# A change to a kernel

A Trainium2 kernel in raw Bass. Each change is traced through the code before it is run; then its result is given, and at the end why.

## The inputs

From the reference program:

~~~python
kernel_name = 'mk_seq_postln_d1_jaxref_r4_906d6c'
~~~

The reference program's inputs, by name, type and shape:

~~~text
L0_attn_x: float32 [8, 512, 256]
L0_attn_W_in: float32 [256, 768]
L0_attn_b_in: float32 [768]
L0_attn_short_w: float32 [768, 3]
L0_attn_short_b: float32 [768]
L0_attn_W1: float32 [3, 64]
L0_attn_b1: float32 [64]
L0_attn_f1: float32 [64]
L0_attn_W2: float32 [64, 64]
L0_attn_b2: float32 [64]
L0_attn_f2: float32 [64]
L0_attn_W3: float32 [64, 256]
L0_attn_b3: float32 [256]
L0_attn_filter_bias: float32 [256]
L0_attn_W_out: float32 [256, 256]
L0_attn_b_out: float32 [256]
L0_ffn_gate_w: float32 [16, 256]
L0_ffn_w1: float32 [16, 128, 256]
L0_ffn_w3: float32 [16, 128, 256]
L0_ffn_w2: float32 [16, 256, 128]
L0_ffn_sw1: float32 [128, 256]
L0_ffn_sw3: float32 [128, 256]
L0_ffn_sw2: float32 [256, 128]
~~~

## The kernel

This version passes the check below. Parts that the changes do not touch are left out, as marked.

~~~python
from contextlib import ExitStack
import numpy as np
import concourse.bass as bass
from concourse import mybir
F32 = mybir.dt.float32
F32R = mybir.dt.float32r
I32 = mybir.dt.int32
U32 = mybir.dt.uint32
ALU = mybir.AluOpType
ACT = mybir.ActivationFunctionType
AXX = mybir.AxisListType.X
P = 128
B, L, D = 8, 512, 256
TT = L // P
DC = D // P
UC = 3 * DC
NF = L // 2 // P
HF = 64
E, TOPK, HID = 16, 4, 128
PARTS = TOPK + 1
NTOK = B * L
ROW = D + 2
UNROLL = 8
AT_H, AT_A, AT_Y = 2, 4, 5
PAIRS = UNROLL // 2
RING = 2 * UNROLL
# ... lines 27 to 33 left out
TFULL = (CUTS[0] * L * TOPK - E * (P - 1)) // P // UNROLL
GTILE = [CUTS[1] * L * TOPK // P // UNROLL * UNROLL]
GTILE.append(NTILE - GTILE[0])
SPARE = NTILE - B * L * TOPK // P
REGION = B * L + P
NROWS = E * REGION + SPARE * P
SEG = NCLASS * E
W13, W2 = E * DC * 2 * HID, E * D
# ... lines 42 to 47 stand in the diff
PI2_HI, PI2_MID, PI2_LO = 6.28125, 0.0019350051879882812, 3.019916050561733e-07
PI_MAX = 3.1415925
def shape_constants():
# ... lines 51 to 83 left out
def after(eng, sem, value):
    if not isinstance(value, int) or value > 0:
        eng.wait_ge(sem, value)
# ... lines 87 to 90 left out
def build(nc, io, out):
    ctx = ExitStack()
    with ctx:
        def sb(name, shape, dt=F32):
            return ctx.enter_context(nc.sbuf_tensor(name, shape, dt))
        def sem(name):
            return ctx.enter_context(nc.semaphore(name))
        rows_d = nc.dram_tensor("expert_rows", [NROWS, ROW], F32, kind="Internal").ap()
        parts_d = nc.dram_tensor("token_parts", [NTOK * PARTS + NPAD, D], F32, kind="Internal").ap()
        w_out = sb("w_out", [P, DC, D])
# ... lines 101 to 106 stand in the diff
        fpar = sb("fpar", [HF, 4])
        bout = sb("bout", [P, D])
        ident = sb("ident", [P, P])
# ... lines 110 to 113 left out
        dest = sb("dest", [P, TT * TOPK], I32)
# ... lines 115 to 131 left out
        row = sb("row", [P, TT, TOPK, ROW])
        x1T = sb("x1T", [P, DC, L])
# ... lines 134 to 146 left out
        aT = sb("aT", [P, L])
# ... lines 148 to 168 left out
        tab_row = bout[0:1, 0:NTILE].bitcast(I32)
        tab_e = sb("tab_e", [1, 2 * AT_Y + NTILE + 2 * UNROLL], I32)
        pad_row = sb("pad_row", [1, E], I32)
# ... lines 172 to 180 stand in the diff
            w_in_lo = ab_("w_in_lo", [P, DC, 3 * D], F32R)
            xT_hi = ab_("xT_hi", [P, DC, L], F32R)
            xT = as_read("xT", [P, DC, L])
            xT_lo = ab_("xT_lo", [P, DC, L], F32R)
            spec = ab_("spec", [P, NF, 2, 2 * D])
            even = ab_("even", [P, NF, 2 * D])
            V = ab_("V", [P, 2, 2 * D])
# ... lines 188 to 218 stand in the diff
                             "ld_ffn", "ld_moe", "ld_route", "ld_dump"))
        ld_xT, ld_xhi, pool_xlo = sem("ld_xT"), sem("ld_xhi"), sem("pool_xlo")
        first_hi, first_lo = sem("first_hi"), sem("first_lo")
        ld_xtok = sem("ld_xtok")
        ln_bn, ln_mv, ln_var, ln_sd, ln_rstd, ln_nmr = (
            sem(n) for n in ("ln_bn", "ln_mv", "ln_var", "ln_sd", "ln_rstd", "ln_nmr"))
        k_mm, k_arg, k_sin, k_filt, k_fwd, k_even, k_sum, zeroed = (
            sem(n) for n in ("k_mm", "k_arg", "k_sin", "k_filt", "k_fwd", "k_even", "k_sum", "zeroed"))
        pe_u, pe_fwd, pe_y, pe_x1T, pe_gate, pe_h, pe_zT, pe_o, pe_sh, pe_rank = (
            sem(n) for n in ("pe_u", "pe_fwd", "pe_y", "pe_x1T", "pe_gate", "pe_h", "pe_zT", "pe_o",
                             "pe_sh", "pe_rank"))
        act_u, act_s, act_even, act_x1T, act_exp, act_silu, act_zT, act_x1, act_row = (
            sem(n) for n in ("act_u", "act_s", "act_even", "act_x1T", "act_exp", "act_silu", "act_zT", "act_x1", "act_row"))
        dve_V, dve_mul, dve_prod, dve_Y, dve_conv, dve_z, dve_y, dve_lg, dve_aT, dve_top, dve_r, dve_acc, dve_slot, dve_row = (
            sem(n) for n in ("dve_V", "dve_mul", "dve_prod", "dve_Y", "dve_conv", "dve_z", "dve_y", "dve_lg", "dve_aT", "dve_top",
                             "dve_r", "dve_acc", "dve_slot", "dve_row"))
        pool_xb, pool_conv, pool_seen, dve_seen = (sem(n) for n in ("pool_xb", "pool_conv", "pool_seen", "dve_seen"))
        act_tap = sem("act_tap")
        scattered = sem("scattered")
        stored = [sem(f"stored{q}") for q in range(2)]
        cut_made, tabled, padded, tab_made, tab_ready = sem("cut_made"), sem("tabled"), sem("padded"), sem("tab_made"), sem("tab_ready")
        ld_xt = [sem(f"ld_xt{q}") for q in range(RING)]
        t_xT, t_h, t_aT, t_y = (sem(n) for n in ("t_xT", "t_h", "t_aT", "t_y"))
# ... lines 242 to 248 stand in the diff
        end_mv, end_var, end_root, end_nmr = (sem(n) for n in ("end_mv", "end_var", "end_root", "end_nmr"))
        end_ld = [sem(f"end_ld{t}") for t in range(TT)]
        pe_sum, act_sum = sem("pe_sum"), sem("act_sum")
        ARG_N, TOP_N, SLOT_N = 7, 2 * TT + 4, 5
        TAB_AT = ((0, 3, 7, 11), (17, 22, 26, 30))
        ZEROED = 8 + UC
        BATCH_ROWS = 16 * TT * TOPK
# ... lines 256 to 288 left out
        def has_next(i):
            return not (isinstance(i, int) and i >= B - 1)
        def two_next(i):
            return not (isinstance(i, int) and i >= B - 2)
        def is_end(i):
            return isinstance(i, int) and i == B - 1
        def has_this(i):
            return not (isinstance(i, int) and i == B)
        def x1_bank(i, c):
            return c if is_end(i) else 6 + c
# ... lines 299 to 305 stand in the diff
                    turn(g, j, q, h, *b)
                    if b:
                        last(*b, 2 * j)
# ... lines 309 to 340 left out
        def _(sp):
# ... lines 342 to 371 left out
            def body(i, q, h):
# ... lines 373 to 376 left out
                if isinstance(i, int) and i == LAST_B + 1:
# ... lines 378 to 381 left out
                    for n in range(NPART):
                        sp.dma_start(w13_lo[:, n * PART:(n + 1) * PART].bitcast(F32).rearrange("p (e c n) -> p e c n", e=k, c=DC),
                                     io["w13"][n * k:(n + 1) * k].rearrange("e (c p) n -> p e c n", p=P)).then_inc(ld_w13[n], 16)
                    sp.wait_ge(pe_fwd, 2 * NF * B)
                    sp.wait_ge(dve_Y, 2 * NF * B)
                    sp.dma_start(w2_lo[:, :].bitcast(F32).rearrange("p (e d) -> p e d", e=E),
                                 io["w2"].rearrange("e h d -> h e d")).then_inc(ld_w2, 16)
                    table_row(0)
                if has_next(i):
                    sp.wait_ge(dve_r, 2 * (i + 1))
# ... lines 392 to 396 left out
            sp.wait_ge(scattered, BATCH_ROWS * CUTS[0])
            sp.wait_ge(tab_ready, 32)
            sp.wait_ge(dve_r, 2 * B)
            first_row, pad_at, calls = [], [], []
            def turn(g, j, q, h, *b):
                if not back(g, j, q, h, 0):
                    return
                if j == 0:
                    if isinstance(g, int) and g == TFULL:
                        sp.wait_ge(scattered, BATCH_ROWS * B)
                        sp.wait_ge(padded, 16 * E)
                        sp.wait_ge(tab_ready, 64)
                    calls.append(g)
                    first_row[:] = load_several(sp, tab_row[0:1, bass.ds(g * UNROLL, UNROLL)], UNROLL,
                                                f"row{len(calls)}", NROWS - P)
                after(sp, t_a, 2 * (g * PAIRS + j + 1) - RING)
                for u in (2 * j, 2 * j + 1):
                    sp.dma_start(xt[:, q * UNROLL + u, :], rows_d[bass.ds(first_row[u], P), :]).then_inc(ld_xt[q * UNROLL + u], 16)
                if isinstance(g, int) and 3 <= g < 3 + SPREAD:
# ... lines 416 to 459 left out
        def _(pool):
# ... lines 461 to 485 left out
            def body(i, q, h):
                if is0(i):
                    pool.dma_start(w13_hi[:, :].rearrange("p (e c n) -> p e c n", e=E, c=DC),
                                   io["w13"].rearrange("e (c p) n -> p e c n", p=P)).then_inc(ld_moe, 16)
                    pool.dma_start(w2_hi[:, :].rearrange("p (e d) -> p e d", e=E),
                                   io["w2"].rearrange("e h d -> h e d")).then_inc(ld_moe, 16)
# ... lines 492 to 499 left out
                if not is0(i):
                    pool.wait_ge(dve_slot, SLOT_N * i)
                    pool.wait_ge(dve_row, 3 * i)
                    late = isinstance(i, int) and i >= B - 1
# ... lines 504 to 506 left out
                    for n in range(TT * TOPK):
                        if late and n % TOPK == 0:
                            pool.wait_ge(act_row, TT * (i - 1) + n // TOPK + 1)
                        scatter(n, 1 - q, row_of(i - 1))
            def scatter(n, q, src):
                pool.indirect_dma_start(
                    out=rows_d, out_offset=bass.IndirectOffsetOnAxis(ap=slot[q][:, n:n + 1], axis=0),
                    in_=src[:, n // TOPK, n % TOPK, :], in_offset=None).then_inc(scattered, 16)
            batches(pool, body, 3, B - 3)
            def turn(g, j, q, h, *b):
                pair = back(g, j, q, h, AT_Y)
                if pair:
                    _, v, q_, _, k = pair
                    pool.wait_ge(t_goes, k + 1)
                    pool.wait_ge(t_yc, k + 1)
                    pool.sem_inc(pool_seen, 1)
                    for u in (2 * v, 2 * v + 1):
                        pool.indirect_dma_start(
                            out=parts_d,
                            out_offset=bass.IndirectOffsetOnAxis(ap=goes[:, q_ * UNROLL + u:q_ * UNROLL + u + 1].bitcast(U32), axis=0),
                            in_=ty[:, u, :], in_offset=None
# ... lines 528 to 544 left out
        def _(pe_e):
            te_ = nc.tensor
            def forward(f, src, done, i=0):
                for s in range(2):
# ... lines 549 to 551 left out
                    for part in range(2):
                        for t in range(2):
                            mm = te_.matmul(ps[:, part * D:(part + 1) * D],
# ... lines 555 to 557 left out
            def project_u(i, pieces=range(UC)):
                for n in pieces:
# ... lines 560 to 570 left out
                    for c in range(DC):
                        for part, (w, x) in enumerate(((w_in_hi, xT_hi), (w_in_lo, xT_hi), (w_in_hi, xT_lo))):
                            mm = te_.matmul(bank[n % 2][:, :], w[:, c, m * P:(m + 1) * P], x[:, c, :],
                                            start=(c == 0 and part == 0), stop=(c == DC - 1 and part == 2))
                    mm.then_inc(pe_u, 1)
            def first_piece(m):
                for part, (w, x) in enumerate(((w_in_hi, xT_hi), (w_in_lo, xT_hi), (w_in_hi, xT_lo))):
                    pe_e.wait_ge(first_lo if part else first_hi, (2 + DC, DC, DC + 1)[part])
                    for c in range(DC):
                        mm = te_.matmul(bank[0][:, :], w[:, c, m * P:(m + 1) * P], x[:, c, :],
                                        start=(c + part == 0), stop=(c == DC - 1 and part == 2))
                mm.then_inc(pe_u, 1)
            def transpose_z(i):
# ... lines 584 to 587 left out
                for t in range(TT):
                    at = t // 2 + (t % 2) * 2 * P
                    for c in range(DC):
                        mm = te_.transpose(bank[zT_bank(i) + t // 2][:, (t % 2) * D + c * P:(t % 2) * D + (c + 1) * P],
# ... lines 592 to 594 left out
            def project_out(i):
                pe_e.wait_ge(dve_y, DC * (i + 1))
                for t in range(TT):
                    for c in range(DC):
                        mm = te_.matmul(bank[4 + t // 2][:, (t % 2) * D:(t % 2 + 1) * D],
# ... lines 600 to 608 left out
            te_.matmul(bank[5][0:HF, :], fw2, h1T, start=True, stop=True).then_inc(k_mm, 1)
# ... lines 610 to 613 left out
            for t in range(TT):
                at = t // 2 + (t % 2) * 2 * P
                mm = te_.matmul(bank[2 + t // 2][:, (t % 2) * D:(t % 2 + 1) * D], h2T[:, at:at + 2 * P - 1:2],
                                fw3, start=True, stop=True)
                if t % 2:
                    mm.then_inc(k_mm, 1)
# ... lines 620 to 630 left out
            def body(i, q, h):
                if has_this(i):
                    pe_e.wait_ge(act_zT, 2 * (i + 1))
                    after(pe_e, dve_aT, i - 1)
                    for f in range(NF):
                        if is0(i):
                            pe_e.wait_ge(k_sum, 2 * (f + 1))
# ... lines 638 to 643 stand in the diff
                        gates(i)
                if has_this(i):
                    after(pe_e, dve_r, 2 * i)
                    for f in range(NF):
                        pe_e.wait_ge(dve_Y, 2 * (NF * i + f + 1))
                        for c in range(DC):
                            for s in range(2):
                                for part in range(2):
                                    mm = te_.matmul(bank[4 + c][:, s * 2 * P:(s + 1) * 2 * P],
                                                    Y[:, f, s, part * D + c * P:part * D + (c + 1) * P],
                                                    inv[:, part * NF + f, s * 2 * P:(s + 1) * 2 * P],
                                                    start=(f + s + part == 0), stop=(f == NF - 1 and s + part == 2))
                            if f == NF - 1:
                                mm.then_inc(pe_y, 1)
                if is_end(i):
                    ranks(i, 6)
                    project_out(i)
# ... lines 661 to 669 stand in the diff
                if has_next(i):
                    transpose_z(i + 1)
                if has_this(i) and not is_end(i):
                    project_out(i)
# ... lines 674 to 679 stand in the diff
                    pe_e.wait_ge(dve_acc, 2 * (i - 1))
                elif has_this(i):
                    pe_e.wait_ge(dve_V, 2 * NF * (i + 1))
                else:
                    pe_e.wait_ge(dve_slot, SLOT_N * (i - 1))
                for c in range(DC):
                    for t in range(TT):
                        mm = te_.transpose(bank[x1_bank(i, c)][:, t * P:(t + 1) * P],
                                           x1[1 - q][:, t, c * P:(c + 1) * P], ident[:, :])
                    mm.then_inc(pe_x1T, 1)
            def gates(i, to=0):
                pe_e.wait_ge(act_x1T, 2 * i)
                if has_next(i):
                    pe_e.wait_ge(act_u, UC * (i + 2))
                    after(pe_e, dve_acc, 2 * (i - 1))
                for t in range(TT):
                    for c in range(DC):
                        mm = te_.matmul(bank[to][:, t * E:(t + 1) * E], x1T[:, c, t * P:(t + 1) * P],
                                        gate[:, c, :], start=(c == 0), stop=(c == DC - 1))
                mm.then_inc(pe_gate, 1)
# ... lines 700 to 713 stand in the diff
            def ranks(i, to):
                pe_e.wait_ge(dve_top, TOP_N * i)
                if has_next(i):
                    pe_e.wait_ge(act_zT, 2 * (i + 2))
                for s in range(TT + 1):
                    at = TT - s
                    mm = te_.matmul(bank[to][:, 0:(TT + 1) * E], (ones if s else tri)[:, :],
                                    maskp[:, at:at + TT + 1, :].rearrange("p t e -> p (t e)"),
                                    start=(s == 0), stop=(s == TT))
                mm.then_inc(pe_rank, 1)
# ... lines 724 to 730 stand in the diff
                te_.matmul(ps, x_hi, w_lo, start=False, stop=False)
                return te_.matmul(ps, x_lo, w_hi, start=False, stop=last)
            expert, calls, summed = [], [], []
            def load_experts(g):
                calls.append(g)
                n = 2 * (PAIRS - AT_H + AT_Y)
                expert[:] = load_several(pe_e, tab_e[0:1, bass.ds(g * UNROLL, n)], n, f"expert{len(calls)}", E - 1)
            def turn(g, j, q, h, *b):
# ... lines 739 to 741 left out
                if pair:
                    _, v, _, _, k = pair
                    if isinstance(k, int) and k == 0:
                        pe_e.wait_ge(dve_slot, SLOT_N * B)
# ... lines 746 to 748 left out
                    for a in range(2):
                        mm = te_.transpose(bank[4 + v % 2][:, a * P:(a + 1) * P], ta[:, v % 2, a, :], ident[:, :])
                    mm.then_inc(t_aT, 1)
                pair = back(g, j, q, h, AT_H)
# ... lines 753 to 760 stand in the diff
                        for c in range(DC):
                            at = bass.ds(e * (DC * 2 * HID) + c * 2 * HID, 2 * HID)
                            mm = products((w13_hi[:, at], w13_lo[:, at]),
# ... lines 764 to 774 stand in the diff
                        for c in range(DC):
                            mm = te_.transpose(bank[j % 2][:, (a * DC + c) * P:(a * DC + c + 1) * P], xt[:, at, c * P:(c + 1) * P],
                                               ident[:, :])
                    mm.then_inc(t_xT, 1)
                pair = back(g, j, q, h, AT_Y)
                if pair:
                    _, v, _, _, k = pair
                    if isinstance(k, int) and k == 0:
                        pe_e.wait_ge(dve_acc, 2 * B)
                    pe_e.wait_ge(t_alo, k + 1)
                    for a in range(2):
                        at = bass.ds(expert[2 * j + a] * D, D)
                        mm = products((w2_hi[:, at], w2_lo[:, at]), (taT_hi[:, v % 2, a, :], taT_lo[:, v % 2, a, :]),
                                      bank[6 + v % 2][:, a * D:(a + 1) * D], True, True)
                    mm.then_inc(t_y, 1)
# ... lines 790 to 792 left out
            def sum_one(b, t):
# ... lines 794 to 802 left out
                for k in range(PARTS):
                    mm = te_.matmul(bank[4 + t // 2][:, 0:D], ident[:, :], part[k], start=(k == 0), stop=(k == PARTS - 1))
                mm.then_inc(pe_sum, 1)
# ... lines 806 to 814 left out
        def _(act):
            sc = nc.scalar
# ... lines 817 to 829 left out
            def short_conv(i, q):
                def first_tap(n):
# ... lines 832 to 840 left out
                    sc.activation(dst, up[n][:, 0:L], ACT.Identity, bias=s_b[:, m:m + 1],
                                  scale=tap(0, m)).then_inc(act_s, 1)
# ... lines 843 to 855 left out
            def x0_taps(i):
# ... lines 857 to 860 left out
                for n in range(VC, UC):
                    act.wait_ge(act_tap, 2 * DC * i + n - VC + 1)
                    sc.activation(up[n][:, 2:], up[n][:, 2:], ACT.Identity, scale=tap(2, ORDER[n])).then_inc(act_tap, 1)
            def store_acc(i, q):
                act.wait_ge(dve_acc, 2 * (i + 1))
                sc.dma_start(parts_d[bass.ds(i * L * PARTS, L * PARTS), :].rearrange("(t p k) d -> p t k d", p=P, k=PARTS)[:, :, TOPK, :],
                             acc[:, :, :]).then_inc(stored[q], 16)
            def copy_zT(i):
                after(act, pe_fwd, 2 * NF * i)
                for h in range(2):
                    act.wait_ge(pe_zT, 2 * i + h + 1)
                    sc.copy(zt[:, 2 * h:2 * h + 2, :].rearrange("p t d -> p (t d)"), bank[zT_bank(i) + h][:, :]).then_inc(act_zT, 1)
            def copy_even(n, f, src, done):
                act.wait_ge(src, 2 * (NF * n + f) + 1)
                after(act, dve_V, 2 * (NF * (n - 1) + f + 1))
                sc.copy(even[:, f, :], bank[SUMS[f][0]][:, :]).then_inc(done, 1)
# ... lines 877 to 881 left out
            def body(i, q, h):
                if has_this(i):
                    copy_even(i, 0, pe_fwd, act_even)
                if not is0(i):
                    act.wait_ge(ln_nmr, i)
                    after(act, dve_acc, 2 * (i - 2))
                    for t in range(TT):
                        sc.activation(x1[1 - q][:, t, :], r[:, t, :], ACT.Identity, bias=nmr[:, t:t + 1],
                                      scale=rstd[:, t:t + 1]).then_inc(act_x1, 1)
                if has_this(i):
                    copy_even(i, 1, pe_fwd, act_even)
                if has_this(i) and not (is0(i) or is1(i)):
# ... lines 894 to 920 stand in the diff
                    fill_rows(i - 1, 1 - q)
# ... lines 922 to 936 stand in the diff
            def turn(g, j, q, h, *b):
                pair = back(g, j, q, h, AT_A)
                if pair:
                    _, v, _, _, k = pair
                    act.wait_ge(t_aT, k + 1)
                    sc.copy(taT_hi[:, v % 2, :, :].rearrange("p a t -> p (a t)"), bank[4 + v % 2][:, 0:2 * P]).then_inc(t_ahi, 1)
                pair = back(g, j, q, h, AT_H)
                if pair:
                    _, v, _, _, k = pair
                    act.wait_ge(t_h, k + 1)
                    sc.activation(tsl[:, v % 2, :, :], bank[2 + v % 2][:, :].rearrange("p (a n) -> p a n", a=2)[:, :, 0:HID],
                                  ACT.Silu).then_inc(t_sl, 1)
                if b and j == 1:
                    copy_sum(b[0], b[1], 1)
                pair = back(g, j, q, h, 0)
                if pair:
# ... lines 953 to 958 stand in the diff
                    sc.copy(goes[:, at:at + 2], xt[:, at:at + 2, D + 1].bitcast(I32)).then_inc(t_goes, 1)
                pair = back(g, j, q, h, AT_Y)
                if pair:
                    g_, v, _, _, k = pair
                    act.wait_ge(t_y, k + 1)
                    for u in (2 * v, 2 * v + 1):
                        after(act, res_out[u], 16 * g_)
                    sc.copy(ty[:, 2 * v:2 * v + 2, :].rearrange("p a d -> p (a d)"), bank[6 + v % 2][:, :]).then_inc(t_yc, 1)
            def copy_sum(b, q, t):
                act.wait_ge(pe_sum, pe_sums(b, t))
                sc.copy(s1[q][:, t, :], bank[4 + t // 2][:, 0:D]).then_inc(act_sum, 1)
            def finish(b, q, h, half):
# ... lines 971 to 973 left out
                for t in range(half * END_HALF, (half + 1) * END_HALF):
                    sc.activation(ob[q][:, t, :], s1[q][:, t, :], ACT.Identity, bias=nmr[:, t:t + 1],
                                  scale=rstd[:, t:t + 1]).then_inc(act_x1, 1)
            def store(b, q):
                act.wait_ge(act_x1, TT * (B + b + 1))
                sc.dma_start(out[bass.ds(b, 1)].rearrange("o (t p) d -> p (o t) d", p=P), ob[q]).then_inc(stored[q], 16)
# ... lines 980 to 988 left out
            def end():
# ... lines 990 to 997 left out
                for n in range(END_HALF):
                    sc.activation(ob[q][:, n, :], s1[q][:, n, :], ACT.Identity, bias=nmr[:, n:n + 1],
                                  scale=rstd[:, n:n + 1]).then_inc(act_x1, 1)
# ... lines 1001 to 1004 left out
                sc.activation(ob[q][:, t, :], s1[q][:, t, :], ACT.Identity, bias=nmr[:, t:t + 1],
                              scale=rstd[:, t:t + 1]).then_inc(act_x1, 1)
            tiles(act, turn, 2, None, last, end)
        @block.vector
        def _(dve):
# ... lines 1010 to 1097 left out
            def product(i, f):
# ... lines 1099 to 1107 left out
                ve.tensor_tensor(prodA[:, :, :], V[:, :, :], spec[:, f, :, :], ALU.mult).then_inc(dve_mul, 1)
                ve.tensor_tensor(split(prodB[:, :, :]), split(V[:, :, :]), split(spec[:, f, :, :])[:, :, ::-1, :],
                                 ALU.mult).then_inc(dve_mul, 1)
# ... lines 1111 to 1118 left out
            def body(i, q, h):
# ... lines 1120 to 1128 left out
                if is_end(i):
                    top(i)
                if has_this(i):
                    after(dve, pe_o, 2 * i)
                    for c in range(DC):
                        dve.wait_ge(pe_y, DC * i + c + 1)
                        dve.wait_ge(pool_conv, 2 * DC * (i + 1))
                        ve.scalar_tensor_tensor(yx[:, c, :].rearrange("p (m s) -> p m s", s=2),
                                                bank[4 + c][:, :].rearrange("p (s m) -> p m s", s=2), f_bias[:, c:c + 1],
                                                x0[q][:, c, :].rearrange("p (m s) -> p m s", s=2),
# ... lines 1139 to 1168 stand in the diff
                    top(i)
                    gated(i)
                residual(i)
                if not is0(i):
                    add_shared(i, q, h)
                norm_scales(i)
                if not is0(i):
                    slots(i, q, h, 6)
                    end_rows(i - 1)
            def low13(n):
                if n % (PART // LOW) == 0:
                    dve.wait_ge(ld_w13[n // (PART // LOW)], 16)
                at = slice(n * LOW, (n + 1) * LOW)
                ve.tensor_tensor(w13_lo[:, at], w13_lo[:, at].bitcast(F32), w13_hi[:, at].bitcast(F32),
                                 ALU.subtract).then_inc(lo_made, 1)
            def low2(n):
                if n == 0:
                    dve.wait_ge(ld_w2, 16)
                at = slice(n * LOW, (n + 1) * LOW)
                ve.tensor_tensor(w2_lo[:, at], w2_lo[:, at].bitcast(F32), w2_hi[:, at].bitcast(F32),
                                 ALU.subtract).then_inc(lo_made, 1)
            def logits(i, at=0):
                lgt = bank[at][:, 0:TT * E].rearrange("p (t e) -> p t e", e=E)
                dve.wait_ge(pe_gate, i)
                ve.tensor_reduce(out=lmax[:, :], in_=lgt, axis=AXX, op=ALU.max).then_inc(dve_lg, 1)
                dve.wait_ge(dve_lg, 2 * i - 1)
                ve.tensor_tensor(lg[:, :, :], lgt, lmax[:, :].unsqueeze(2).broadcast_to([P, TT, E]),
                                 ALU.subtract).then_inc(dve_lg, 1)
            def top(i):
                n0 = TOP_N * (i - 1)
                dve.wait_ge(act_exp, i)
                dve.sem_inc(dve_seen, 1)
                for t in range(TT):
                    ve.max(m8[:, t, :], ex[:, t, :]).then_inc(dve_top, 1)
                dve.wait_ge(dve_top, n0 + TT)
                ve.tensor_reduce(out=den[:, :], in_=m8[:, :, 0:TOPK], axis=AXX, op=ALU.add).then_inc(dve_top, 1)
                for t in range(TT):
                    ve.max_index(i8[:, t, :], m8[:, t, :], ex[:, t, :]).then_inc(dve_top, 1)
                dve.wait_ge(dve_top, n0 + 2 * TT + 1)
                ve.reciprocal(rden[:, :], den[:, :]).then_inc(dve_top, 1)
                ve.tensor_tensor(onehot[:, :, :, :],
                                 eidx[:, :].unsqueeze(1).unsqueeze(1).broadcast_to([P, TT, TOPK, E]),
                                 i8[:, :, 0:TOPK].unsqueeze(3).broadcast_to([P, TT, TOPK, E]),
                                 ALU.is_equal).then_inc(dve_top, 1)
                dve.wait_ge(dve_top, n0 + 2 * TT + 3)
                after(dve, pe_rank, i - 1)
                ve.tensor_reduce(out=maskp[:, TT:2 * TT, :], in_=onehot[:, :, :, :].rearrange("p t k e -> p t e k"),
# ... lines 1216 to 1222 stand in the diff
                    dve.wait_ge(pe_sh, 2 * (i - 1) + a + 1)
                    ve.tensor_tensor(acc[:, 2 * a:2 * a + 2, :], bank[at + a][:, :].rearrange("p (t d) -> p t d", d=D),
                                     x1[1 - q][:, 2 * a:2 * a + 2, :], ALU.add).then_inc(dve_acc, 1)
            def slots(i, q, h, at):
                n0 = SLOT_N * (i - 1)
                rank = bank[at][:, 0:(TT + 1) * E].rearrange("p (t e) -> p t e", e=E)
                dve.wait_ge(pe_rank, i)
                ve.tensor_tensor(slot_e[:, :, :], rank[:, 0:TT, :], base[:, :].unsqueeze(1).broadcast_to([P, TT, E]),
                                 ALU.add).then_inc(dve_slot, 1)
                dve.wait_ge(dve_slot, n0 + 1)
                ve.tensor_tensor(base[:, :], base[:, :], rank[:, TT, :], ALU.add).then_inc(dve_slot, 1)
                ve.tensor_tensor(onehot[:, :, :, :], onehot[:, :, :, :],
                                 slot_e[:, :, :].unsqueeze(2).broadcast_to([P, TT, TOPK, E]), ALU.mult).then_inc(dve_slot, 1)
                dve.wait_ge(dve_slot, n0 + 3)
                ve.tensor_reduce(out=slot_f[:, :], in_=onehot[:, :, :, :].rearrange("p t k e -> p (t k) e"),
                                 axis=AXX, op=ALU.add).then_inc(dve_slot, 1)
                dve.wait_ge(dve_slot, n0 + 4)
                ve.tensor_copy(slot[1 - q][:, :], slot_f[:, :]).then_inc(dve_slot, 1)
                if not isinstance(i, int) and q == 0:
                    ve.tensor_copy(cuts[:, 0:2, :], cuts[:, 2:3, :].broadcast_to([P, 2, E])).then_inc(cut_made, 1)
                    dve.wait_ge(cut_made, 2 * h - 3)
                    dve.wait_ge(dve_slot, n0 + 2)
# ... lines 1245 to 1247 left out
            def residual(i):
                after(dve, act_x1, TT * i)
                dve.wait_ge(pool_xb, i + 1)
                for a in range(2):
                    dve.wait_ge(pe_o, 2 * i + a + 1)
                    ve.tensor_tensor(r[:, 2 * a:2 * a + 2, :].rearrange("p t d -> p (t d)"), bank[4 + a][:, :],
                                     xtok[:, 2 * a:2 * a + 2, :].rearrange("p t d -> p (t d)"), ALU.add).then_inc(dve_r, 1)
                dve.wait_ge(dve_r, 2 * (i + 1))
                for t in range(TT):
                    norm_stats(r, t)
# ... lines 1258 to 1264 stand in the diff
                               ).then_inc(dve_row, 1)
                dve.wait_ge(dve_row, 3 * i + 2)
                ve.tensor_scalar(dest[:, :], dest[:, :], L * PARTS, None, ALU.add).then_inc(dve_row, 1)
# ... lines 1268 to 1304 left out
            def turn(g, j, q, h, *b):
# ... lines 1306 to 1315 left out
                if pair:
                    _, v, q_, _, k = pair
                    dve.wait_ge(t_sl, k + 1)
                    for a in range(2):
                        ve.scalar_tensor_tensor(ta[:, v % 2, a, :], bank[2 + v % 2][:, (2 * a + 1) * HID:(2 * a + 2) * HID],
                                                xt[:, q_ * UNROLL + 2 * v + a, D:D + 1], tsl[:, v % 2, a, :],
                                                ALU.mult, ALU.mult).then_inc(t_a, 1)
                pair = back(g, j, q, h, 0)
                if pair:
                    _, v, _, _, k = pair
                    dve.wait_ge(t_xhi, k + 1)
# ... lines 1327 to 1332 stand in the diff
                else:
                    dve.wait_ge(ld_last[t], 16 * (b + 1))
                dve.wait_ge(act_x1, TT * (B + b - 1))
                n = dve_adds(b, t)
                dst, src = s1[q][:, t, :], yb_end[t] if is_last(b) else yb[t]
                fifth = acc[:, t, :] if is_last(b) else src[:, TOPK * D:PARTS * D]
                ve.tensor_tensor(src[:, 0:2 * D], src[:, 0:2 * D], src[:, 2 * D:4 * D], ALU.add).then_inc(f_add, 1)
                dve.wait_ge(f_add, n + 1)
                ve.tensor_tensor(dst, src[:, 0:D], src[:, D:2 * D], ALU.add).then_inc(f_add, 1)
# ... lines 1342 to 1348 left out
            def norm_end(b):
                dve.wait_ge(f_root, b + 1)
                ve.scalar_tensor_tensor(nmr[:, :], msum[:, :], -0.5, rstd[:, :], ALU.mult, ALU.mult).then_inc(ln_nmr, 1)
            def half_var(half):
# ... lines 1353 to 1359 left out
                ve.tensor_tensor(mdiff[:, at], mdiff[:, at], mdiff[:, at], ALU.mult).then_inc(end_mv, 1)
                dve.wait_ge(end_mv, n + 3)
                ve.tensor_scalar(var[:, at], var[:, at], 1.0 / D, EPS, ALU.mult, ALU.add).then_inc(end_mv, 1)
# ... lines 1363 to 1429 left out
~~~

## The check

Each version is built for the chip and then run in the instruction-level simulator with its race detector on. The run must end, and the outputs must be finite and agree with the reference within bounds. A version can fail by a data race, a semaphore race, a deadlock, NaN or inf, wrong values, a read of memory that it has not written, or a refusal by the build. The simulator fills memory that was never written with NaN and refuses most reads of bytes that still belong to an earlier tile.

## Change 1, to the kernel above

~~~diff
--- before.py
+++ after.py
@@ -42,6 +42,10 @@
 NPART = 4
 PART = W13 // NPART
 LOW = 1024
+PIECE = 512
+LOW_BANKS = (0, 1, 5, 4, 5, 0, 1, 4)
+GAP = 48
+LOW_PE = W13 - len(LOW_BANKS) * PIECE
 NPAD = (E + SPARE) * P
 EPS = 1e-5
 ROUND = 1.5 * 2.0 ** 23
@@ -101,6 +105,10 @@
         gate = sb("gate", [P, DC, E])
         sw13 = sb("sw13", [P, DC, 2 * HID])
         sw2 = sb("sw2", [P, D])
+        def as_read(name, shape, dt=F32):
+            with nc.sbuf_tensor(name, shape, dt) as place:
+                return place
+        end_parts = as_read("end_parts", [P, TT * TOPK * D])
         w13_hi = sb("w13_hi", [P, W13], F32R)
         w2_hi = sb("w2_hi", [P, W2], F32R)
         chan = sb("chan", [P, 5 * UC + DC])
@@ -172,9 +180,6 @@
         with ExitStack() as half:
             def ab_(name, shape, dt=F32):
                 return half.enter_context(nc.sbuf_tensor(name, shape, dt))
-            def as_read(name, shape):
-                with nc.sbuf_tensor(name, shape, F32) as place:
-                    return place
             up = [ab_(f"up{q}", [P, L + 2]) for q in range(UC)]
             w_in_hi = ab_("w_in_hi", [P, DC, 3 * D], F32R)
             w_in = as_read("w_in", [P, DC, 3 * D])
@@ -188,31 +193,36 @@
             x1c = ab_("x1c", [P, DC, L])
             vc = ab_("vc", [P, DC, L])
             zt = ab_("zt", [P, TT, D])
+            x0 = [ab_("x0_0", [P, DC, L])]
+            row_end = ab_("row_end", [P, TT * TOPK * (ROW - D)])
             prodA = ab_("prodA", [P, 2, 2 * D])
             prodB = ab_("prodB", [P, 2, 2 * D])
-            x0 = [ab_(f"x0_{q}", [P, DC, L]) for q in range(2)]
+            x0.append(ab_("x0_1", [P, DC, L]))
             Y = ab_("Y", [P, NF, 2, 2 * D])
             mats = ab_("mats", [P, TT + 2 * NF, L])
             fwd, inv = mats[:, 0:TT, :], mats[:, TT:, :]
             yx = ab_("yx", [P, DC, L])
         w13_lo = sb("w13_lo", [P, W13], F32R)
         w2_lo = sb("w2_lo", [P, W2], F32R)
-        xt = sb("xt", [P, RING, ROW])
+        gap = sb("gap", [P, GAP])
+        row_last = sb("row_last", [P, TT, TOPK, ROW])
         goes = sb("goes", [P, RING], I32)
+        aT_last = as_read("aT_last", [P, L])
         ty = sb("ty", [P, UNROLL, D])
         ta = sb("ta", [P, 2, 2, HID])
+        minus = as_read("minus", [P, P], F32R)
         tsl = sb("tsl", [P, 2, 2, HID])
         xtT_hi = sb("xtT_hi", [P, 2, 2, DC, P], F32R)
         xtT_lo = sb("xtT_lo", [P, 2, 2, DC, P], F32R)
         taT_hi = sb("taT_hi", [P, 2, 2, P], F32R)
         taT_lo = sb("taT_lo", [P, 2, 2, P], F32R)
-        row_last = sb("row_last", [P, TT, TOPK, ROW])
+        xt = sb("xt", [P, RING, ROW])
         later = row_last[:, :, :, :].rearrange("p t k r -> p (t k r)")
         ob = [later[:, 0:TT * D].rearrange("p (t d) -> p t d", d=D), xtok[:, :, :]]
         more_parts = later[:, TT * D:(TT + PARTS) * D]
         yb = [early[:, t * PARTS * D:(t + 1) * PARTS * D] for t in range(TT - 1)] + [more_parts]
         s1 = [r, x1[0]]
-        yb_end = [w13_hi[:, t * TOPK * D:(t + 1) * TOPK * D].bitcast(F32) for t in range(TT)]
+        yb_end = [end_parts[:, t * TOPK * D:(t + 1) * TOPK * D] for t in range(TT)]
         bank = [ctx.enter_context(nc.psum_tensor(f"bank{q}", [P, 512], F32)) for q in range(8)]
         ld_net, ld_net2, ld_decay, ld_ident, ld_win, ld_chan, ld_fwd, ld_inv, ld_out, ld_ffn, ld_moe, ld_route, ld_dump = (
             sem(n) for n in ("ld_net", "ld_net2", "ld_decay", "ld_ident", "ld_win", "ld_chan", "ld_fwd", "ld_inv", "ld_out",
@@ -242,7 +252,7 @@
         t_xhi, t_xlo, t_sl, t_a, t_ahi, t_alo, t_yc, t_goes = (
             sem(n) for n in ("t_xhi", "t_xlo", "t_sl", "t_a", "t_ahi", "t_alo", "t_yc", "t_goes"))
         ld_w13 = [sem(f"ld_w13_{n}") for n in range(NPART)]
-        ld_w2, lo_made = sem("ld_w2"), sem("lo_made")
+        ld_w2, lo_made, minus_made, pe_low, act_low = (sem(n) for n in ("ld_w2", "lo_made", "minus_made", "pe_low", "act_low"))
         res_out = [sem(f"res_out{u}") for u in range(UNROLL)]
         ld_last = [sem(f"ld_last{t}") for t in range(TT)]
         f_add, f_root, f_ob, end_stored = (sem(n) for n in ("f_add", "f_root", "f_ob", "end_stored"))
@@ -299,7 +309,15 @@
         def zT_bank(i):
             return 4 if is0(i) else 6
         def row_of(i):
-            return row_last if isinstance(i, int) and i == B - 1 else row
+            return row_last if isinstance(i, int) and i == B - 2 else row
+        def rows_gone(i):
+            return BATCH_ROWS * (B - 2 if is_end(i) else i)
+        def aT_of(i):
+            return aT_last if is_end(i) else aT
+        def h_bank(i):
+            return 6 if is_end(i) else 2
+        def piece(n):
+            return slice(LOW_PE + n * PIECE, LOW_PE + (n + 1) * PIECE)
         def tiles(eng, turn, first, between=None, last=None, end=None):
             def group(g, q, h, *b):
                 for j in range(PAIRS):
@@ -638,6 +656,12 @@
                         forward(f, zt, pe_fwd, i)
                 if has_next(i):
                     project_u(i + 1)
+                if not has_this(i):
+                    pe_e.wait_ge(ld_moe, 32)
+                    pe_e.wait_ge(minus_made, 1)
+                    pe_e.wait_ge(dve_r, 2 * B)
+                    for n in range(3):
+                        low_piece(n)
                 if not is0(i):
                     transpose_x1(i, q)
                     if is_end(i):
@@ -661,9 +685,17 @@
                     shared_in(i)
                 elif not has_this(i):
                     gates(i, 4)
-                    shared_out(i - 1)
                     shared_in(i)
+                    pe_e.wait_ge(act_low, 3)
                     ranks(i, 5)
+                    low_piece(3)
+                    pe_e.wait_ge(dve_slot, SLOT_N * (i - 1) + 2)
+                    low_piece(4)
+                    pe_e.wait_ge(dve_aT, i)
+                    shared_out(i - 1, 6)
+                    for n in range(5, len(LOW_BANKS)):
+                        pe_e.wait_ge(act_low, (1, 2, 4)[n - 5])
+                        low_piece(n)
                 elif not is0(i):
                     gates(i)
                     shared_in(i)
@@ -674,6 +706,11 @@
                 if not is0(i) and has_next(i):
                     shared_out(i)
                     ranks(i, 6)
+            def low_piece(n):
+                at = piece(n)
+                pe_e.wait_ge(ld_w13[at.start // PART], 16)
+                te_.matmul(bank[LOW_BANKS[n]][:, :], ident[:, :], w13_lo[:, at].bitcast(F32), start=True, stop=False)
+                te_.matmul(bank[LOW_BANKS[n]][:, :], minus[:, :], w13_hi[:, at], start=False, stop=True).then_inc(pe_low, 1)
             def transpose_x1(i, q):
                 pe_e.wait_ge(act_x1, TT * i)
                 if is_end(i):
@@ -700,14 +737,14 @@
             def shared_in(i):
                 for n in range(2):
                     for c in range(DC):
-                        mm = te_.matmul(bank[2 + n][:, :], sw13[:, c, n * HID:(n + 1) * HID], x1T[:, c, :],
+                        mm = te_.matmul(bank[h_bank(i - 1) + n][:, :], sw13[:, c, n * HID:(n + 1) * HID], x1T[:, c, :],
                                         start=(c == 0), stop=(c == DC - 1))
                 mm.then_inc(pe_h, 1)
             def shared_out(i, to=0):
                 pe_e.wait_ge(dve_aT, i)
                 pe_e.wait_ge(dve_lg, 2 * i)
                 for t in range(TT):
-                    mm = te_.matmul(bank[to + t // 2][:, (t % 2) * D:(t % 2 + 1) * D], aT[:, t * P:(t + 1) * P],
+                    mm = te_.matmul(bank[to + t // 2][:, (t % 2) * D:(t % 2 + 1) * D], aT_of(i - 1)[:, t * P:(t + 1) * P],
                                     sw2[:, :], start=True, stop=True)
                     if t % 2:
                         mm.then_inc(pe_sh, 1)
@@ -724,7 +761,6 @@
             batches(pe_e, body)
             pe_e.wait_ge(ld_moe, 32)
             pe_e.wait_ge(tab_ready, 32)
-            pe_e.wait_ge(dve_acc, 2 * (B - 1))
             def products(parts, x, ps, first, last):
                 (x_hi, x_lo), (w_hi, w_lo) = x, parts
                 te_.matmul(ps, x_hi, w_hi, start=first, stop=False)
@@ -753,8 +789,8 @@
                 if pair:
                     _, v, _, _, k = pair
                     if isinstance(k, int) and k == 0:
-                        shared_out(B, 6)
-                        pe_e.wait_ge(lo_made, (W13 + W2) // LOW)
+                        pe_e.wait_ge(lo_made, (LOW_PE + W2) // LOW)
+                        pe_e.wait_ge(act_low, len(LOW_BANKS))
                     pe_e.wait_ge(t_xlo, k + 1)
                     for a in range(2):
                         e = expert[2 * (j - AT_H + AT_Y) + a]
@@ -764,11 +800,16 @@
                                           (xtT_hi[:, v % 2, a, c, :], xtT_lo[:, v % 2, a, c, :]),
                                           bank[2 + v % 2][:, a * 2 * HID:(a + 1) * 2 * HID], c == 0, c == DC - 1)
                     mm.then_inc(t_h, 1)
+                    if isinstance(k, int) and k == 0:
+                        pe_e.wait_ge(dve_acc, 2 * (B - 1))
+                        shared_out(B, 6)
                 if b and j == 1:
                     pe_e.wait_ge(t_alo, back(g, j, q, h, AT_Y)[4] + 1)
                     sum_one(b[0], 1)
                 pair = back(g, j, q, h, 0)
                 if pair:
+                    if isinstance(g, int) and g == 0 and j < 2:
+                        pe_e.wait_ge(act_low, 6 + j)
                     for a in range(2):
                         at = q * UNROLL + 2 * j + a
                         pe_e.wait_ge(ld_xt[at], 16 * (h + 1))
@@ -894,27 +935,31 @@
                     store_acc(i - 2, q)
                 if has_next(i):
                     short_conv(i + 1, 1 - q)
-                if not has_this(i):
-                    fill_rows(i - 2, q, range(1, 2))
                 if not is0(i):
                     for c in range(DC):
                         act.wait_ge(pe_x1T, 2 * (i - 1) + c + 1)
                         sc.copy(x1T[:, c, :], bank[x1_bank(i, c)][:, :]).then_inc(act_x1T, 1)
                 if not has_this(i):
-                    silu(i - 2)
-                    fill_rows(i - 2, q, range(2, 3))
+                    copy_low(range(3))
                 if has_next(i):
                     x0_taps(i + 1)
                 if not is0(i):
                     act.wait_ge(dve_lg, 2 * i)
                     sc.activation(ex[:, :, :], lg[:, :, :], ACT.Exp).then_inc(act_exp, 1)
+                if is_end(i):
+                    act.wait_ge(pe_fwd, 2 * NF * B)
+                    act.wait_ge(dve_z, DC * B)
+                    act.wait_ge(dve_y, DC * (B - 1))
+                    fill_rows(i - 1, 1 - q)
+                    act.wait_ge(dve_y, DC * B)
+                    sc.activation(minus[:, :], ident[:, :], ACT.Identity, scale=-1.0).then_inc(minus_made, 1)
                 if not has_this(i):
-                    fill_rows(i - 2, q, range(3, TT))
-                    fill_rows(i - 1, 1 - q)
+                    silu(i - 2)
                 if not is0(i) and not is_end(i):
                     silu(i - 1)
                 if not has_this(i):
-                    store_acc(i - 2, q)
+                    fill_rows(i - 1, 1 - q)
+                    copy_low(range(3, len(LOW_BANKS)))
                 if has_next(i):
                     copy_zT(i + 1)
                 if not is0(i) and has_next(i):
@@ -922,15 +967,18 @@
                 if has_this(i):
                     act.wait_ge(ln_var, i + 1)
                     sc.activation(sd[:, :], var[:, :], ACT.Sqrt).then_inc(ln_sd, 1)
-                if is_end(i):
-                    fill_rows(i - 1, 1 - q, range(1))
             def silu(i):
                 act.wait_ge(pe_h, i + 1)
-                after(act, pe_sh, 2 * i)
-                sc.activation(aT[:, :], bank[2][:, :], ACT.Silu).then_inc(act_silu, 1)
+                if not is_end(i):
+                    after(act, pe_sh, 2 * i)
+                sc.activation(aT_of(i)[:, :], bank[h_bank(i)][:, :], ACT.Silu).then_inc(act_silu, 1)
+            def copy_low(pieces):
+                for n in pieces:
+                    act.wait_ge(pe_low, n + 1)
+                    sc.copy(w13_lo[:, piece(n)], bank[LOW_BANKS[n]][:, :]).then_inc(act_low, 1)
             def fill_rows(i, q, ts=range(TT)):
                 if row_of(i) is row:
-                    after(act, scattered, BATCH_ROWS * i)
+                    after(act, scattered, rows_gone(i))
                 for t in ts:
                     sc.copy(row_of(i)[:, t, :, 0:D], x1[q][:, t:t + 1, :].broadcast_to([P, TOPK, D])).then_inc(act_row, 1)
             batches(act, body)
@@ -953,6 +1001,8 @@
                     g_, v, _, _, k = pair
                     act.wait_ge(t_xT, k + 1)
                     sc.copy(xtT_hi[:, v % 2, :, :, :].rearrange("p a c t -> p (a c t)"), bank[v % 2][:, :]).then_inc(t_xhi, 1)
+                    if isinstance(k, int) and k == 1:
+                        store_acc(B - 2, (B - 2) % 2)
                     for u in (2 * v, 2 * v + 1):
                         after(act, res_out[u], 16 * (g_ - 1))
                     at = q * UNROLL + 2 * v
@@ -1139,30 +1189,26 @@
                                                 ALU.add, ALU.mult).then_inc(dve_y, 1)
                 if is_end(i):
                     slots(i, q, h, 6)
+                    end_rows(i - 1)
                     residual(i)
-                    end_rows(i - 1)
                     norm_scales(i)
                     dve.wait_ge(cut_made, 5)
                     table(0)
                     dve.wait_ge(ld_moe, 32)
                     low13(0)
-                    low13(1)
                     return
                 if not has_this(i):
+                    logits(i, 4)
+                    low13(1)
+                    top(i)
                     gated(i - 1)
-                    low13(2)
-                    logits(i, 4)
-                    low13(3)
-                    top(i)
-                    add_shared(i - 1, 1 - q, h - 1 if q == 0 else h)
                     slots(i, q, h, 5)
                     end_rows(i - 1)
-                    for n in range(4, W13 // LOW):
+                    gated(i)
+                    for n in range(2, LOW_PE // LOW):
                         low13(n)
-                    gated(i)
                     for n in range(W2 // LOW):
                         low2(n)
-                    add_shared(i, q, h, 6)
                     return
                 if not is0(i):
                     logits(i)
@@ -1216,7 +1262,7 @@
                                  axis=AXX, op=ALU.add).then_inc(dve_top, 1)
             def gated(i):
                 dve.wait_ge(act_silu, i)
-                ve.tensor_tensor(aT[:, :], bank[3][:, :], aT[:, :], ALU.mult).then_inc(dve_aT, 1)
+                ve.tensor_tensor(aT_of(i - 1)[:, :], bank[h_bank(i - 1) + 1][:, :], aT_of(i - 1)[:, :], ALU.mult).then_inc(dve_aT, 1)
             def add_shared(i, q, h, at=0):
                 after(dve, stored[q], 16 * h)
                 for a in range(2):
@@ -1258,7 +1304,7 @@
                 norm_var(i)
             def end_rows(i):
                 if row_of(i) is row:
-                    after(dve, scattered, BATCH_ROWS * i)
+                    after(dve, scattered, rows_gone(i))
                 ve.tensor_tensor(row_of(i)[:, :, :, D], m8[:, :, 0:TOPK], rden[:, :].unsqueeze(2).broadcast_to([P, TT, TOPK]),
                                  ALU.mult).then_inc(dve_row, 1)
                 ve.tensor_copy(row_of(i)[:, :, :, D + 1].bitcast(I32), dest[:, :].rearrange("p (t k) -> p t k", k=TOPK)
@@ -1327,6 +1373,9 @@
                     ve.tensor_tensor(xtT_lo[:, v % 2, :, :, :].rearrange("p a c t -> p (a c t)"), bank[v % 2][:, :],
                                      xtT_hi[:, v % 2, :, :, :].rearrange("p a c t -> p (a c t)").bitcast(F32), ALU.subtract
                                      ).then_inc(t_xlo, 1)
+                    if isinstance(k, int) and k in (0, 2):
+                        b = B - 1 + k // 2
+                        add_shared(b, b % 2, b // 2, 6)
             def sum_parts(b, q, t):
                 if is_last(b):
                     dve.wait_ge(end_ld[t], 16)
~~~

### Trace

1. Hunks in order.
- Constants: PIECE 512, eight LOW_BANKS, GAP 48, LOW_PE.
- `as_read` moves out, and `end_parts` is laid at `w13_hi`.
- Half layout: `x0_0` and `row_end` precede `prodA`. After `w2_lo`: `gap`, `row_last`, `goes`, `aT_last` (on `ty`), `minus` (on `tsl`), and `xt` last.
- Semaphores `minus_made`, `pe_low`, `act_low`. Helpers `row_of`, `rows_gone`, `aT_of`, `h_bank`, `piece`.
- PE: pieces in body 8, `shared_out(7, 6)`, and `shared_out(8, 6)` moved later in its turn.
- ACT: `fill_rows(6)` whole in body 7, `minus`, `copy_low`, store of batch 6 in turn k=1.
- DVE: fewer `low13`, `add_shared` in turns k=0 and k=2, and `end_rows` uses `rows_gone`.

2. Counts. W13 = 16*2*256 = 8192, so LOW_PE = 4096. DVE runs `low13` 0 to 3 and `low2` 0 to 3, which is 8 increments. PE waits (4096+4096)/1024 = 8. The pieces cover columns 4096 to 8191, loads `ld_w13[2]` and `[3]`, each waited. The counts agree.

3. Layout, in bytes from the start of the half. With 32-byte padding `up` takes 6*2080 = 12480. The following tensors then put `x1c` at 49344, `vc` 53440, `zt` 57536, `x0_0` 61632, `row_end` 65728 and `prodA` 65856. The other side: 32768+16384+192 = 49344 for `row_last`, ending at 65856. So `row_last` covers exactly x1c, vc, zt, x0_0 and row_end. The padding is inferred from this fit. The region ends at 107008 against 106816 for the half, so growth is small.

4. Does `fill_rows(6)` overwrite live data? ACT waits `pe_fwd` 32 (zt read), `dve_z` 16 (x1c, vc read) and `dve_y` 14 (batch 6 was the last reader of `x0_0`). DVE's `end_rows(6)` follows the y products, which wait `pe_y` 16, after PE's forward. Those lines cover the hazards.

5. `minus` lies at 76160, inside `x0_1` (74048 to 78144). ACT waits `dve_y` 16 first. `aT_last` at 65920 is on `prodA`, whose last use precedes `pe_y` 16. `ty` and `tsl` are first written by ACT after `t_y` and `t_h`, behind PE's reads. `xt` from 90496 covers `mats` and `yx`. SP's `dve_r` 16 implies `pe_o` 16, so both were read.

6. Banks in PE body 8. Pieces 0, 1, 2 use banks 0, 1, 5 after `dve_r` 16; logits(7) precedes residual(7) on DVE's strict FIFO. `gates(8, 4)` writes bank 4. `shared_in(8)` writes 6 and 7 after `act_x1T` 16. `act_low` 3 frees bank 5 for ranks. `dve_top` 8*TOP_N frees bank 4 for piece 3. `dve_slot` 37 is the second reader of ranks, freeing bank 5 for piece 4. `dve_aT` 8 frees 6 and 7 for `shared_out(7, 6)`. Pieces 5, 6, 7 wait 1, 2, 4 for banks 0, 1, 4. Turns j=0 and j=1 wait 6 and 7 on banks 0 and 1.

7. A cycle? ACT body 8 copies three pieces, then exp, silu(6), silu(7), rows, and five copies. PE has issued shared_in(8) before `act_low` 3, so silu(7) gets `pe_h` 8. DVE's gated(7) follows silu(6), and ranks needs only top(8). Turns: DVE k=0 makes `dve_acc` 14, ACT k=1 stores batch 6 (`stored[0]` = 64), PE turn 2 makes `pe_sh` 16, and DVE k=2 waits 64 and 16. PE at AT_Y waits `dve_acc` 16. The chain advances.

8. Operands: each piece is an fp32 identity product, then an F32R product by minus identity, in one 512-column bank, start on the first. ACT writes PSUM to SBUF. Legal, and it gives w - hi.

9. Semaphore `scattered`. Batch b adds 256. Before, batch 6 went to `row`, so both fills waited 6*256 = 1536 before Pool could scatter batch 6. No batch 6 increment could then help meet that wait. Now `row_of(6)` is `row_last`, and the guard `if row_of(i) is row:` skips the wait for ACT and DVE. Pool's printed waits for batch 6 are `dve_slot` 35, `dve_row` 21 and `act_row` 25 to 28; none needs batch 5's scatters complete.

10. Can the wait be met by other increments? `fill_rows(7)` and `end_rows(7)` wait `rows_gone(7)` = 1536 on the same semaphore. Batches 5 and 6 (16 DMAs each) may both be in flight. The Trainium skill's DMA page says DMAs of one queue are not completion-ordered, and that two in flight on one semaphore can fill each other's count. So 1536 can be reached with part of batch 6 while one batch 5 scatter still reads `row`, which the fill overwrites. Lines 504 to 506 on Pool are left out and could hold another wait; none is printed.

11. The removed wait guarded more. `slots(8)` copies into `slot[1]`, read by batch 5's scatters (body 6 also has q=0). Formerly `end_rows(6)` had waited 1536 on DVE before that copy. Now the first such wait on DVE is in `end_rows(7)`, after the copy. Nothing printed orders them. SP's wait on `BATCH_ROWS * CUTS[0]` is exposed likewise if CUTS[0] is 6; its value is left out.

12. Weighing. Space, banks, piece counts and turn order hold. The one fault is the lost exclusivity of `scattered`: a wait for six batches that the seventh batch's increments can help meet, with the `slot[1]` and `row` races beside it. The forecast is a semaphore race, with doubt left for the unseen Pool lines and for how strictly the detector treats one queue.

Verdict before the run: it fails with a semaphore race (chance of passing: 42 in 100).

### Result

The version failed with a semaphore race.

~~~text
SemaphoreRace: Activation (I-7059) waits for semaphore $171 scattered >= 1536, which can be met by Pool (I-1558) (incremented it to 1296), Pool (I-1561) (incremented it to 1312), Pool (I-1564) (incremented it to 1328), Pool (I-1567) (incremented it to 1344), Pool (I-1570) (incremented it to 1360), Pool (I-1573) (incremented it to 1376), Pool (I-1576) (incremented it to 1392), Pool (I-1579) (incremented it to 1408), Pool (I-1582) (incremented it to 1424), Pool (I-1585) (incremented it to 1440), Pool (I-1588) (incremented it to 1456), Pool (I-1591) (incremented it to 1472), Pool (I-1594) (incremented it to 1488), Pool (I-1597) (incremented it to 1504), Pool (I-1600) (incremented it to 1520), Pool (I-1603) (incremented it to 1536) and also by Pool (I-1610) (incremented it to 1552), Pool (I-1613) (incremented it to 1568), Pool (I-1616) (incremented it to 1584), Pool (I-1619) (incremented it 
~~~

## Trying a fix

Steps 10 and 11 found it: Activation's `scattered >= 1536` is `fill_rows(7)`; Pool I-1558 to I-1603 finish batch 5, while batch 6 starts at 1552. Pool must count 1536 before batch 6, and DVE before `slots(8)` rewrites `slot[1]`. The message is cut after I-1619.

~~~diff
--- before.py
+++ after.py
@@ -520,4 +520,6 @@
                     pool.wait_ge(dve_row, 3 * i)
                     late = isinstance(i, int) and i >= B - 1
+                    if is_end(i):
+                        pool.wait_ge(scattered, rows_gone(i))
                     if not late:
                         pool.wait_ge(act_row, TT * i)
@@ -1203,4 +1205,5 @@
                     top(i)
                     gated(i - 1)
+                    dve.wait_ge(scattered, rows_gone(i - 1))
                     slots(i, q, h, 5)
                     end_rows(i - 1)
~~~

Batch 6's increments now follow a Pool wait that counted all 1536 earlier ones, so they no longer race with later waits for that count. DVE's wait protects `slot[1]` from batch 5's reads. Batches 0 to 5 need neither new wait, so no cycle appears, and no tile grows. The remaining risk is a second fault in the new layout, the moved stores or a left-out line that the first message hid. Chance of passing: 77 in 100.

The patched version passed the check.

The run confirms that the two waits together pass the check; neither was run alone, and the patched version was not run on a chip. The patch cures the fault, and gives up the overlap of batch 6's scatters with batch 5's. "Pool must count 1536 before batch 6" is too strong: a separate semaphore for batch 6's scatters would also keep its increments out of the fill's wait. The printed code shows no further place to mend.

## Why change 1 failed

The rule is that an increment which a wait did not count is safe if it is ordered after that wait, or after the increments that the wait counted. The Trainium skill's DMA page gives the ground: two DMAs in flight that share a semaphore can pass a wait early. Before the change, the fills of batch 6 waited for the first six batches because they wrote `row`. By that page a chip could overwrite `row` under a batch 5 scatter (not run).

The trace in hindsight. Steps 9 and 10 decided it: the skipped wait and the shared count. Step 5 is false in "`xt` from 90496 covers `mats` and `yx`". `mats` spans 86336 to 102720, so its first 4160 bytes lie below `xt`, under `xtT_lo` and the `taT` pair. The verdict does not rest on this.

Step 10 left the unprinted Pool lines open; the result shows that they hold no wait that orders the two batches. The `slot[1]` race in step 11 follows from the printed code, and the patched version removes it with `dve.wait_ge(scattered, rows_gone(i - 1))`. The message, as far as it is printed, does not name it. The step 11 doubt about `CUTS[0]` = 6 no longer matters in the patched version: Pool's wait holds batch 6 back until the first six batches are counted.

To carry over. When a change moves one batch's DMAs to a separate buffer and so skips its reuse wait, check whether that wait also kept the batch's increments out of a later threshold on the shared semaphore. Check too which other buffers, such as an index buffer, it protected.
